# A change to a kernel

A Trainium2 kernel in raw Bass. Each change is traced through the code before it is run; then its result is given, and at the end why.

## The inputs

From the reference program:

~~~python
kernel_name = 'mk_gnn_ffn_d2_gnn_r8_1ed52c'
~~~

The reference program's inputs, by name, type and shape:

~~~text
x: float32 [6250, 256]
src: int32 [106250]
dst: int32 [106250]
edge_weight: float32 [106250]
L0_gnn_W6: float32 [256, 256]
L0_gnn_b6: float32 [256]
L0_gnn_W7: float32 [256, 256]
L0_gnn_b7: float32 [256]
L0_gnn_Wp: float32 [256, 256]
L0_gnn_bp: float32 [256]
L0_ffn_Wr: float32 [256, 8]
L0_ffn_br: float32 [8]
L0_ffn_W1: float32 [8, 256, 512]
L0_ffn_b1: float32 [8, 512]
L0_ffn_W2: float32 [8, 512, 256]
L0_ffn_b2: float32 [8, 256]
L0_ffn_gamma: float32 [256]
L0_ffn_beta: float32 [256]
L1_gnn_W1: float32 [256, 256]
L1_gnn_b1: float32 [256]
L1_gnn_W2: float32 [256, 256]
L1_gnn_b2: float32 [256]
L1_ffn_gate_w: float32 [256, 8]
L1_ffn_gate_b: float32 [8]
L1_ffn_w1: float32 [8, 256, 1024]
L1_ffn_b1: float32 [8, 1024]
L1_ffn_w2: float32 [8, 1024, 256]
L1_ffn_b2: float32 [8, 256]
~~~

## The kernel

This version passes the check below. Parts that the changes do not touch are left out, as marked.

~~~python
import concourse.bass as bass
from concourse import mybir
from contextlib import ExitStack
N = 6250
D = 256
NE = 106250
P = 128
NT = -(-N // P)
# ... lines 9 to 16 stand in the diff
ROW1 = D + 4
Q = 4
RS_ = 8
PX = (NT - 1) * D // (Q * ROW1)
ROUND = RS_ + PX
PXT = -(-PX * Q * ROW1 // D)
NB = -(-NE // (P * P))
# ... lines 24 to 30 stand in the diff
HIGH = NP // LOW
NPW = NP + W
# ... lines 33 to 36 left out
assert FIRST + LAP * NI + 4 + U <= NBT
NG = -(-NE // (P * P)) * P // Q
BK = 4
EC = NB * P
E0, F0 = 8, 512
E1, F1 = 8, 1024
# ... lines 43 to 52 stand in the diff
KS = 18
SL = KS * P
# ... lines 55 to 58 left out
UNITS = -(-NLT // 2)
PARTED = KS // 4 + 1
RK = 4
C3 = 3
NGK = 124
# ... lines 64 to 93 left out
class Count:
    def __init__(self, sem, base=0):
        self.sem, self.base, self.k, self.i, self.per = sem, base, 0, None, 0
# ... lines 97 to 111 left out
def gnn_ffn(nc, x, src, dst, edge_weight, W6, b6, W7, b7, Wp, bp, Wr, br, W1a, b1a, W2a, b2a, gamma, beta,
            G1, g1, G2, g2, gate_w, gate_b, w1, b1, w2, b2, out):
    f32, i32, u32, i16, bf16 = (mybir.dt.float32, mybir.dt.int32, mybir.dt.uint32, mybir.dt.int16, mybir.dt.bfloat16)
    ALU, ACT, AX, ENG = mybir.AluOpType, mybir.ActivationFunctionType, mybir.AxisListType, mybir.EngineType
    def ts(t, w):
        return bass.ds(t * w, w)
    def a_node(t):
        return t.with_bounds(min_val=0, max_val=N)
    tab1 = nc.dram_tensor("tab1", [NP, ROW1], f32).ap()
# ... lines 121 to 128 stand in the diff
    tab1_v = tab1.rearrange("(h l) d -> l h d", l=LOW)
    ctx = ExitStack()
    with ctx:
        def sb(name, shape, dt=f32):
            return ctx.enter_context(nc.sbuf_tensor(name, shape, dt))
        def sem(name):
            return ctx.enter_context(nc.semaphore(name))
        X = sb("X", [P, NT * D])
        ACC = sb("ACC", [P, (NT + 1) * D])
        WORK = sb("WORK", [P, 14912])
        SRC = sb("SRC", [P, EC], i32)
        DST = sb("DST", [P, EC])
        HSB = sb("HSB", [P, 8 * D])
        EW, NRM, BC = HSB[:, 0:EC], HSB[:, EC:2 * EC], HSB[:, 2 * EC:2 * EC + D]
        assert 2 * EC + D == 8 * D and KS == 18
        XIN = sb("XIN", [P, U * D])
# ... lines 145 to 152 left out
        TRI = sb("TRI", [P, P])
# ... lines 154 to 157 left out
        IDX = sb("IDX", [P, Q], i32)
        IOTA = sb("IOTA", [P, P], i16)
        VALID = sb("VALID", [P, NT])
        MV = sb("MV", [P, NT * 2])
        RS = sb("RS", [P, NT])
# ... lines 163 to 166 left out
        R7 = sb("R7", [P, U])
# ... lines 168 to 175 stand in the diff
        PRD = sb("PRD", [P, 4 * Q])
# ... lines 177 to 180 left out
        NMR = sb("NMR", [P, NT])
# ... lines 182 to 191 left out
        OPR = CNT
# ... lines 193 to 199 stand in the diff
        B1L = sb("B1L", [P, E1 * FC1])
        PSA = ctx.enter_context(nc.psum_tensor("PSA", [P, 8 * 512], f32))
        PS = [PSA[:, b * 512:(b + 1) * 512] for b in range(8)]
# ... lines 203 to 250 left out
        RSL, NEG = WORK[:, 13952:13953], WORK[:, 13953:13954]
# ... lines 252 to 293 left out
        LOH = [[WORK[:, o + k * P:o + (k + 1) * P].bitcast(bf16) for k in range(2)] for o in (D2, D3)]
        UNH = [[WORK[:, o + D + k * D:o + D + (k + 1) * D].bitcast(bf16) for k in range(2)] for o in (D2, D3)]
# ... lines 296 to 321 left out
        H1 = WORK[:, 0:FC1 * CAP]
        XT1 = WORK[:, 7824:7824 + KC * CAP]
        YS = WORK[:, 9780:9780 + 2 * RB * D]
        W1L = ACC[:, 0:2 * KC * F1]
        W2L = ACC[:, 4096:4096 + 2 * FC1 * D]
        RBF = ACC[:, 8192:8192 + 2 * RB * ROW1]
# ... lines 328 to 338 stand in the diff
        OH = WORK[:, GY:GY + NY]
        RESET = [WORK[:, GY + NY + k * 128:GY + NY + (k + 1) * 128] for k in range(2)]
        LG = WORK[:, GY + NY + 256:GY + NY + 256 + NT * EM]
        GZ = GY + NY + 256 + NT * EM
# ... lines 343 to 351 stand in the diff
        s_meta, s_metad, s_metal = sem("chunk_ends_ready"), sem("chunk_ends_stored"), sem("chunk_ends_loaded")
# ... lines 353 to 360 left out
        s_din, s_dibd = sem("incoming_degrees_ready"), sem("degrees_spread")
# ... lines 362 to 368 stand in the diff
        s_xin, s_xtp, s_xt = sem("tile_in"), sem("tile_transposed"), sem("transposed_tile_copied")
# ... lines 370 to 373 left out
        s_row = [sem(f"rows_gathered_{q}") for q in range(RS_)]
        s_rx = [sem(f"first_rows_or_token_rows_gathered_{q}") for q in range(PX)]
# ... lines 376 to 388 left out
        s_tt, s_ft = sem("sums_transposed"), sem("transposed_sums_copied")
# ... lines 390 to 393 left out
        s_v7, s_d7 = sem("variances_of_7"), sem("deviations_of_7")
# ... lines 395 to 411 stand in the diff
        block = ctx.enter_context(nc.Block())
# ... lines 413 to 419 stand in the diff
            n = BEGIN[layer] + g
# ... lines 421 to 423 left out
        TURNS = turn_of(1, NGR - 1) + 1
# ... lines 425 to 434 left out
        def wait_rows(engine, layer, g):
            if in_x(layer, g):
                engine.wait_ge(s_rx[slot_of(layer, g)], 16 * Q * (g // ROUND + 1))
            elif layer >= 2:
                k, q = late_turn(layer, g)
# ... lines 440 to 445 stand in the diff
            return v.rearrange("p (t e) -> p t e", e=E1)
        def by_block(v):
            return v.rearrange("p (c n) -> p c n", c=KC)
        def window_count(engine, g):
            return nc.values_load_multi_w_load_instructions(
                EXTRA[0:1, bass.ds(g, 1)], engines=(engine,), min_val=0, max_val=NP // W,
# ... lines 452 to 488 left out
        def group_of(i):
            return [i0 <= i < i1 for i0, i1 in GROUPS].index(True)
# ... lines 491 to 512 left out
        def _(sp):
# ... lines 514 to 578 left out
            for sb_t, dr in ((BA, b6), (BC, bp), (GAM, gamma), (BET, beta)):
                sp.dma_start(sb_t[:, :], dr.rearrange("(a d) -> a d", a=1).to_broadcast([P, D])).then_inc(s_par, 16)
            sp.dma_start(GBS[:, :], gate_b.rearrange("(a d) -> a d", a=1).to_broadcast([P, E1])).then_inc(s_par, 16)
            sp.dma_start(WRS[:, :].rearrange("p (k e) -> p k e", k=KC),
                         Wr.rearrange("(k p) e -> p k e", p=P)).then_inc(s_par, 16)
            sp.dma_start(GWS[:, :].rearrange("p (k e) -> p k e", k=KC)[:, :, 0:E1],
                         gate_w.rearrange("(k p) e -> p k e", p=P)).then_inc(s_par, 16)
            sp.dma_start(SM[0:1, 8:8 + E0], br.rearrange("(a e) -> a e", a=1)).then_inc(s_par, 16)
            with nc.allow_non_contiguous_dma(reason="256 elements, once"):
                sp.dma_start(B7C[:, :], b7.rearrange("(c p) -> p c", p=P)).then_inc(s_par, 16)
            store_table(TAB1, tab1)
# ... lines 590 to 599 stand in the diff
                        .then_inc(s_b1, 16)
            sp.wait_ge(s_din, 1)
            sp.dma_start(degrees_d, DEGROW[:, 0:NP]).then_inc(s_cst, 16)
            sp.wait_ge(s_cst, 16)
            sp.dma_start(DIB[:, 0:NP], degrees_d[0:1, :].to_broadcast([P, NP])).then_inc(s_dibd, 16)
            with nc.allow_non_contiguous_dma(reason="6272 elements, once"):
# ... lines 606 to 620 left out
            with sp.If(window_count(ENG.SP, NG + 1) > 0):
# ... lines 622 to 625 left out
                sp.dma_start(X[0:LAST, full * D:NT * D], x[full * P:N, :]).then_inc(s_rs, 16)
# ... lines 627 to 637 left out
            for k, e in enumerate(chosen):
                sp.dma_start(W2S[:, k * FC0 * D:(k + 1) * FC0 * D].rearrange("p (k f) -> p k f", k=FC0),
                             W2a[bass.ds(e, 1), :, :].rearrange("e (k p) f -> p (e k) f", p=P)).then_inc(s_fl, 16)
                sp.dma_start(B2P[:, k * D:(k + 1) * D], b2a[bass.ds(e, 1), :].to_broadcast([P, D])).then_inc(s_fl, 16)
# ... lines 642 to 650 left out
            for sb_t, dr in ((BA, g1), (BB, g2)):
                sp.dma_start(sb_t[:, :], dr.rearrange("(a d) -> a d", a=1).to_broadcast([P, D])).then_inc(s_w, 16)
# ... lines 653 to 667 left out
            def load_expert(e):
                k = e % 2
                sp.dma_start(W1L[:, k * KC * F1:(k + 1) * KC * F1].rearrange("p (k f) -> p k f", k=KC),
                             w1[e].rearrange("(k p) f -> p k f", p=P)).then_inc(s_lw[k], 16)
# ... lines 672 to 713 stand in the diff
            po.iota(BOUND.bitcast(i32), pattern=[[242, NGR]], base=-7 * 242, channel_multiplier=0).then_inc(s_const, 1)
            def gather_edges(layer, tab, width):
                for g in range(GROUPS_OF[layer]):
                    m = turn_of(layer, g)
                    if layer == 2 and g < RK:
                        po.wait_ge(s_free, 4 + BEGIN[2])
                    elif layer >= 2:
                        po.wait_ge(s_p, BEGIN[layer] + g - RK + 1)
# ... lines 722 to 729 left out
                    for k, rows in enumerate(rows_of(layer, g)):
                        c = Q * g + k
                        po.indirect_dma_start(
                            out=rows[:, 0:width], out_offset=None, in_=tab[:, :],
                            in_offset=bass.IndirectOffsetOnAxis(ap=SRC[:, c:c + 1].bitcast(u32), axis=0))\
# ... lines 735 to 740 left out
            def gather_wide(tab, width):
                with po.If(window_count(ENG.Pool, NG) > 0):
                    with po.Fori(0, NGR) as g:
                        with po.If(window_count(ENG.Pool, g) > 0):
                            hold(s_ri, po.snap(turn))
                            for k in range(Q):
                                po.indirect_dma_start(
                                    out=ROWS[k][:, 0:width], out_offset=None, in_=tab[:, :],
                                    in_offset=bass.IndirectOffsetOnAxis(ap=IDX[:, k:k + 1].bitcast(u32), axis=0))\
# ... lines 750 to 755 left out
            po.memset(DEGROW, 0.0).then_inc(s_accz, 1)
# ... lines 757 to 767 left out
            po.wait_ge(s_dost, 16)
# ... lines 769 to 777 left out
            gather_edges(2, tab3, D)
# ... lines 779 to 818 stand in the diff
        def _(pe):
            pe.wait_ge(s_const, 14)
# ... lines 821 to 978 left out
            def count_unit(layer, n):
# ... lines 980 to 983 left out
                low, units = LOH[i][n % 2], UNH[i][n % 2]
# ... lines 985 to 1162 left out
            sum_edges(3)
            def positions(j):
# ... lines 1165 to 1170 stand in the diff
                    .then_inc(s_cum, 1)
            def turn_sums(t):
                if t >= BK:
                    pe.wait_ge(s_ft, NT * 3 + t - BK + 1)
# ... lines 1175 to 1180 stand in the diff
            for t in range(NT):
                if t + BK - 1 < NT:
# ... lines 1183 to 1189 left out
                last.then_inc(s_u6, 1)
# ... lines 1191 to 1212 stand in the diff
                    if q >= 4:
# ... lines 1214 to 1221 left out
                for r in range(RB):
# ... lines 1223 to 1225 left out
                    if e or r >= BK:
                        pe.wait_ge(s_1y, RB * e + r - BK + 1)
                    for f in range(FC1):
                        if not r and f == FC1 - 1:
                            pe.wait_ge(s_1h, NU1 * (e + 1) - 1)
                        last = pe.matmul(PS[BK + r % BK][0:rows, 0:D],
                                         H1[:, f * CAP + r * P:f * CAP + r * P + rows],
# ... lines 1233 to 1240 stand in the diff
        @block.scalar
        def _(ac):
# ... lines 1243 to 1248 left out
            ac.dma_start(X[0:LAST, full * D:NT * D], x[full * P:N, :]).then_inc(s_x, 16)
            ac.wait_ge(s_const, 14)
            def deviation_of_batch(i, n):
                ac.wait_ge(s_vb, NI * n + i + 1)
                ac.activation(SD[:, U * i:U * (i + 1)].rearrange("p (t a) -> p t a", a=1),
                              MV[:, 2 * U * i:2 * U * (i + 1)].rearrange("p (t c) -> p t c", c=2)[:, :, 1:2],
                              ACT.Sqrt, bias=EPSL[:, :]).then_inc(s_sb, 1)
            def normalise_first(t):
                if t >= 2 * U and t % U == 0:
                    ac.wait_ge(s_stg, t - U)
                ac.activation(stage(t), X[:, t * D:(t + 1) * D], ACT.Identity, bias=NMR[:, t:t + 1],
                              scale=RS[:, t:t + 1]).then_inc(s_put, 1)
# ... lines 1261 to 1265 left out
            ac.activation(weight_columns[:, :, 1:2], ONE[:, 0:1].rearrange("p (c a) -> p c a", a=1)
                          .to_broadcast([P, NC, 1]), ACT.Copy).then_inc(s_ewo, 1)
            for b in range(NBT):
# ... lines 1269 to 1271 left out
                for j in range(HB - PB):
                    k, c = b % 2 * HB + j, HB * b + j
                    last = ac.activation(LOWW[:, k * LOW:(k + 1) * LOW], LO[:, k * LOW:(k + 1) * LOW], ACT.Copy,
                                         scale=EW[:, c:c + 1])
# ... lines 1276 to 1468 left out
            def copy_last(t):
                if t >= BK:
                    ac.wait_ge(s_u6, t - BK + 1)
                ac.wait_ge(s_tt, NT * 3 + t + 1)
                ac.activation(FT[t % BK], slot_f(t), ACT.Copy).then_inc(s_ft, 1)
            def square(t):
                ac.wait_ge(s_a6, t + 1)
                if t >= 2:
                    ac.wait_ge(s_vb, NI * 3 + t - 1)
                ac.activation(SQD[t % 2], X[:, t * D:(t + 1) * D], ACT.Square, bias=LG[:, t * EM + E1:(t + 1) * EM],
                              accum_out=SSQ[:, t:t + 1]).then_inc(s_vb, 1)
                if t % U == U - 1:
                    i = t // U
# ... lines 1482 to 1495 stand in the diff
                ac.activation(TA[:, a:b], TA[:, a:b], ACT.Exp).then_inc(s_eo, 1)
            for g in range(NGK):
# ... lines 1498 to 1500 left out
                for k in gates_of(g):
                    n, turn = divmod(k, 3)
                    if turn == 1 and n < NT + KC:
                        ac.wait_ge(s_lt, n + 1)
                        if n >= 2:
                            ac.wait_ge(s_gate, n - 1)
                        ac.activation(XG[n % 2], slot_n(n), ACT.Copy).then_inc(s_lc, 1)
            ac.wait_ge(s_gate, NT + KC + 1)
            ac.activation(LG, PS[6][:, 0:NT * EM], ACT.Copy).then_inc(s_lc, 1)
            for c in range(KC):
                ac.activation(WG[:, c * DG + D:(c + 1) * DG], slot_g(NT + c), ACT.Copy).then_inc(s_lc, 1)
            ac.activation(GSUM[:, :], slot_g(NT + KC), ACT.Copy).then_inc(s_lc, 1)
            for t in range(BK - 1):
                copy_last(t)
            for t in range(NT):
# ... lines 1516 to 1518 left out
                    square(t - 1)
# ... lines 1520 to 1532 stand in the diff
                    if e and r == 0:
                        ac.wait_ge(s_1u, NU1 * e)
                    rows = min(P, CAP - r * P)
# ... lines 1536 to 1541 stand in the diff
                    ac.wait_ge(s_b1, 16 * E1)
                for q in range(NU1):
                    f, h0, hn = q // 2, (q % 2) * HALF, (HALF, CAP - HALF)[q % 2]
                    ac.wait_ge(s_1u, NU1 * e + q + 1)
# ... lines 1546 to 1551 stand in the diff
                ve.wait_ge(s_dv, dve.now())
# ... lines 1553 to 1570 left out
            ve.memset(E_SRC[:, (NB - 1) * P:NB * P], N - 1).then_inc(s_pad, 1)
            ve.memset(E_DST[:, (NB - 1) * P:NB * P], N).then_inc(s_pad, 1)
# ... lines 1573 to 1836 left out
            def wide_group(layer, g, whole):
                extra = window_count(ENG.DVE, g)
                with ve.If(extra > 0):
                    base = a_node(first_node(g))
# ... lines 1841 to 1845 left out
                    up, low = nc.values_load_multi_w_load_instructions(
# ... lines 1847 to 2044 left out
            def wide_degrees():
                with ve.If(window_count(ENG.DVE, NG) > 0):
                    with ve.Fori(0, NGR) as g:
                        extra = window_count(ENG.DVE, g)
                        with ve.If(extra > 0):
                            base = a_node(first_node(g))
# ... lines 2051 to 2122 left out
            def add_to_mean(t):
                scale = RSL if t == NT - 1 else RS[:, t:t + 1]
# ... lines 2125 to 2437 left out
            def list_first():
                lists = by_pair(PAIRS_S)[:, 0:2 * UNITS, :]
                nodes, codes = EW[:, 0:2 * UNITS], EW[:, 2 * UNITS:4 * UNITS]
                whole, places = (NRM[:, k * UNITS:(k + 2) * UNITS].bitcast(i32) for k in (0, 2))
# ... lines 2442 to 2601 left out
            def stage_third(i):
                tk = slice(U * i, U * (i + 1))
# ... lines 2604 to 2677 left out
            def prepare_gating(g):
# ... lines 2679 to 2686 left out
                ve.wait_ge(s_nid, 2)
# ... lines 2688 to 2693 left out
                for k in range(2):
                    ends = RESET[k][:, 0:E1 * (U * (k + 1) + 1)].rearrange("p (e s) -> p s e", e=E1)[:, 0:1, :]
# ... lines 2696 to 2703 stand in the diff
            def by_tile(v, t0, t1):
                return v[:, t0 * E1:t1 * E1].rearrange("p (t e) -> p t e", e=E1)
            def by_logit(t0, t1):
                return LG[:, t0 * EM:t1 * EM].rearrange("p (t e) -> p t e", e=EM)
            def spread(v, t0, t1):
                return v[:, t0:t1].rearrange("p (t a) -> p t a", a=1).to_broadcast([P, t1 - t0, E1])
            def choose(j):
                t0, t1 = (U * i for i in GROUPS[j])
                ve.wait_ge(s_n6, GROUPS[j][1])
# ... lines 2713 to 2724 left out
                ve.tensor_tensor(ta, lg, spread(MX, t0, t1), ALU.subtract).then_inc(s_ei, 1)
# ... lines 2726 to 2735 left out
                if t1 == NT:
                    step(ve.tensor_tensor(oh, oh, spread(VALID, t0, t1), ALU.mult))
                    settle()
                ve.tensor_tensor_scan(counts_of(CUM, j), RESET[(t1 - t0) // U - 1][:, 0:E1 * (t1 - t0 + 1)],
# ... lines 2740 to 2747 stand in the diff
                ve.tensor_tensor(counts_of(CU, j), gate_of(j)[:, 256:256 + E1 * (t1 - t0 + 1)],
                                 counts_of(OH, j), ALU.mult).then_inc(s_pos, 1)
                settle()
                if t1 < NT:
                    ve.tensor_copy(ends_of(OH, j + 1, 0), ends_of(CUM, j, t1 - t0))
                step(ve.reciprocal(PRB[:, tk], SE[:, tk]))
# ... lines 2754 to 2774 stand in the diff
                step(ve.reciprocal(RS[:, tk], SD[:, tk]))
# ... lines 2776 to 2789 stand in the diff
                if not t:
                    ve.wait_ge(s_lc, NT + KC + 4)
                x_t, lg_t = X[:, t * D:(t + 1) * D], LG[:, t * EM:(t + 1) * EM]
                step(ve.scalar_tensor_tensor(lg_t, slot_6(t)[:, D:DG], DINV[:, t:t + 1], lg_t, ALU.mult, ALU.add))
                ve.scalar_tensor_tensor(x_t, slot_6(t)[:, 0:D], DINV[:, t:t + 1], x_t, ALU.mult, ALU.add)\
# ... lines 2795 to 2836 stand in the diff
                    step(ve.tensor_scalar(YM[0:rows], v, 0.0, 0.0, ALU.mult, ALU.is_equal))
                    settle()
                    step(ve.tensor_tensor(c, c, o, ALU.mult))
# ... lines 2840 to 2847 stand in the diff
        'L1_ffn_w2', 'L1_ffn_b2']
# ... lines 2849 to 2863 left out
~~~

## The check

Each version is built for the chip and then run in the instruction-level simulator with its race detector on. The run must end, and the outputs must be finite and agree with the reference within bounds. A version can fail by a data race, a semaphore race, a deadlock, NaN or inf, wrong values, a read of memory that it has not written, or a refusal by the build. The simulator fills memory that was never written with NaN and refuses most reads of bytes that still belong to an earlier tile.

## Change 1, to the kernel above

~~~diff
--- before.py
+++ after.py
@@ -9,8 +9,6 @@
 NP = NT * P
 LAST = N - (NT - 1) * P
 U = 7
-VR = 4
-RL = 4 * U
 GROUPS = ((0, 2), (2, 4), (4, 5), (5, 6), (6, 7))
 NI = NT // U
 KC = D // P
@@ -24,7 +22,6 @@
 NC = -(-(-(-NE // P)) // 16) * 16
 NGR = NC // Q
 AHEAD = 4
-BEHIND = 5
 UP, DOWN = 2, 4
 W = 64
 LOW = 64
@@ -43,10 +40,9 @@
 FC0, FC1 = F0 // P, F1 // P
 CAP = -(-(5 * N) // (4 * E1))
 RB = -(-CAP // P)
-LASTR = CAP - (RB - 1) * P
 HALF = (CAP + 1) // 2
-DUMP = E1 * CAP
-CLEAR = -(-DUMP // (16 * P))
+BLOCKS = E1 * RB
+AT_ONCE = 2 * RB
 GT = U * P
 EM = E1 + 1
 DG = D + EM
@@ -121,8 +117,7 @@
     tab2 = nc.dram_tensor("tab2", [NP, D], f32).ap()
     tab3 = nc.dram_tensor("tab3", [NP, D], f32).ap()
     tab4 = nc.dram_tensor("tab4", [NP, D], f32).ap()
-    slots_x = nc.dram_tensor("slots_x", [DUMP + NP, ROW1], f32).ap()
-    before_y = nc.dram_tensor("before_y", [NP, D], f32).ap()
+    before_y = nc.dram_tensor("before_y", [NP, ROW1], f32).ap()
     meta_d = nc.dram_tensor("meta_d", [2, EC], f32).ap()
     degrees_d = nc.dram_tensor("degrees_d", [3, NP], f32).ap()
     ends_d = nc.dram_tensor("ends_d", [P, NC], f32).ap()
@@ -168,8 +163,7 @@
         NR7 = sb("NR7", [P, U])
         SSQ = sb("SSQ", [P, NT])
         NRV = sb("NRV", [P, NT])
-        IDS = sb("IDS", [P, NT], i32)
-        IDB = sb("IDB", [P, 2 * RB], i32)
+        IDB = sb("IDB", [P, BLOCKS], i32)
         DIE = sb("DIE", [P, 4 * Q])
         DIX = sb("DIX", [P, Q])
         DRX = sb("DRX", [P, Q])
@@ -193,7 +187,7 @@
         LOOPS = sb("LOOPS", [P, NT])
         OFFW = sb("OFFW", [P, 1])
         THR = sb("THR", [P, 1])
-        FILL = sb("FILL", [P, ROW1])
+        FILL = sb("FILL", [P, P])
         GBS = sb("GBS", [P, E1])
         GSUM = sb("GSUM", [P, EM])
         B1S = sb("B1S", [P, 2 * FC0])
@@ -328,11 +322,10 @@
         B2L = [GAM, BET]
         YV, YC, YE = ([XT[:, (3 * k + n) * D:(3 * k + n + 1) * D] for k in range(2)] for n in range(3))
         YM = XT[:, 6 * D:7 * D].bitcast(i32)
-        WGT = MV[:, 0:2 * RB]
         NX = NT * E1
         G0 = 8960 + BK * D
         PA, E8, E8I = (WORK[:, G0 + k * NX:G0 + (k + 1) * NX] for k in range(3))
-        MX, SE, PRB, IXF, POS, KEP, SLT, DMP, NIDI, NID, DMN = (
+        MX, SE, PRB, IXF, POS, KEP, SLT, SLH, NIDI, NID, SLL = (
             WORK[:, G0 + 3 * NX + k * 64:G0 + 3 * NX + k * 64 + NT] for k in range(11))
         NY = E1 * (NT + len(GROUPS))
         GY = G0 + 3 * NX + 11 * 64
@@ -343,9 +336,13 @@
         TA, CU, CUM = (WORK[:, GZ + o:GZ + o + n] for o, n in ((0, NX), (NX, NY), (NX + NY, NY)))
         SQD = [WORK[:, GZ + NX + 2 * NY + k * D:GZ + NX + 2 * NY + (k + 1) * D] for k in range(2)]
         assert GZ <= 13120 and GZ + NX + 2 * NY + 2 * D <= 14912
-        RING = [WORK[:, u * ROW1:(u + 1) * ROW1] for u in range(RL)]
-        RINGS = WORK[:, 0:RL * ROW1].rearrange("p (u d) -> p u d", d=ROW1)
-        assert RL * ROW1 <= 8960
+        SLOT_LOW = [WORK[:, k * 2 * U * P:(k + 1) * 2 * U * P] for k in range(2)]
+        SLOT_NODE = [WORK[:, (4 * U + k * U) * P:(4 * U + (k + 1) * U) * P] for k in range(2)]
+        NUMBERS = WORK[:, 6 * U * P:6 * U * P + P]
+        NODES, NONE = (WORK[:, 6 * U * P + P + k * BLOCKS:6 * U * P + P + (k + 1) * BLOCKS] for k in range(2))
+        SCALES = WORK[:, 6 * U * P + P + 2 * BLOCKS:6 * U * P + P + 2 * BLOCKS + 4 * NT]
+        SLI = [WORK[:, 6144 + k * 64:6144 + k * 64 + NT].bitcast(i32) for k in range(3)]
+        assert 2 * BLOCKS == P and 6 * U * P + P + 2 * BLOCKS + 4 * NT <= 6144
         s_pad, s_const = sem("pads_set"), sem("constants_ready")
         s_x, s_e, s_w, s_par = sem("x_loaded"), sem("edges_loaded"), sem("weights_loaded"), sem("parameters_loaded")
         s_ef, s_et, s_es = sem("edges_as_floats"), sem("edges_transposed"), sem("edge_columns_ready")
@@ -362,7 +359,7 @@
         s_cst, s_cld = sem("counts_stored"), sem("count_columns_loaded")
         s_ewo, s_nmx = sem("weights_and_ones"), sem("negative_means_ready")
         s_hg, s_slo = sem("weighted_onehots_from_gpsimd"), sem("low_parts_ready")
-        s_dost, s_accz, s_zf = sem("degree_column_stored"), sem("sums_cleared"), sem("slots_cleared")
+        s_dost, s_accz = sem("degree_column_stored"), sem("sums_cleared")
         s_sz = sem("first_sums_cleared")
         s_vb, s_sb = sem("variances_of_batch"), sem("deviations_of_batch")
         s_run, s_tot = sem("running_sums_ready"), sem("totals_and_route_logits")
@@ -395,17 +392,17 @@
         s_sq, s_nr = sem("squares_ready"), sem("lengths_ready")
         s_gate, s_pos = sem("rows_times_gate"), sem("positions_read")
         s_n6 = sem("last_scales")
-        s_nrm, s_lt, s_lc = sem("rows_normalised"), sem("old_rows_transposed"), sem("old_rows_copied")
+        s_z, s_lt, s_lc = sem("block_normalised"), sem("old_rows_transposed"), sem("old_rows_copied")
         s_b1 = sem("second_biases_loaded")
         s_nid = sem("numbers_ready")
         s_ei, s_eo = sem("gate_exp_input"), sem("gate_exp_done")
-        s_oh, s_cum, s_ix = sem("choices_ready"), sem("positions_summed"), sem("slots_known")
-        s_sct = [sem(f"batches_scattered_{k}") for k in range(RL // U)]
+        s_oh, s_cum, s_hot = sem("choices_ready"), sem("positions_summed"), sem("slot_onehots_ready")
+        s_idp, s_ida, s_xe = sem("slots_filled"), sem("slot_nodes_added"), sem("node_scales_ready")
         s_lw = [sem(f"expert_loaded_{k}") for k in range(2)]
         s_1t, s_1x, s_1u = sem("rows_transposed"), sem("rows_copied"), sem("up1_product")
         s_1h, s_1d, s_1y = sem("hidden1_ready"), sem("down1_product"), sem("y_taken")
         s_ys = [sem(f"blocks_scattered_{k}") for k in range(2)]
-        s_xg, ALL_RX = s_rx[0:U], 16 * Q * 2
+        s_xg = s_rx[0:RB] + s_row
         s_idb, s_sum, s_out, s_by = sem("tokens_known"), sem("block_final"), sem("out_stored"), sem("rows_stored")
         s_dv = sem("vector_steps")
         dve = Count(s_dv)
@@ -413,7 +410,6 @@
         TAB1, TAB2, TAB3, TAB4 = range(4)
         NU = 2 * FC0 * 2
         NU1 = FC1 * 2
-        PARTS = ((0, RB - 1, P), (RB - 1, RB, LASTR))
         def in_x(layer, g):
             return layer == 0 and g < 2 * ROUND and g % ROUND >= RS_
         def turn_of(layer, g):
@@ -440,6 +436,16 @@
                 engine.wait_ge(s_row[q], 16 * Q * (len(range(q, TURNS, RS_)) + k + 1))
             else:
                 engine.wait_ge(s_row[slot_of(layer, g)], 16 * Q * (turn_of(layer, g) // RS_ + 1))
+        def rows_of_block(n):
+            return min(P, CAP - n % RB * P)
+        def block_of(n):
+            k = n % AT_ONCE
+            return RBF[0:rows_of_block(n), k * ROW1:(k + 1) * ROW1]
+        def block_landed(engine, n):
+            k, before = n % AT_ONCE, 2
+            if k >= RB:
+                before = len(range(k - RB, TURNS, RS_)) + (len(range(k - RB, 2 * NGK, RK)) if k - RB < RK else 0)
+            engine.wait_ge(s_xg[k], 16 * Q * before + 16 * (n // AT_ONCE + 1))
         def per_tile(v, width):
             return v.rearrange("p (t a) -> p t a", a=1).to_broadcast([P, NT, width])
         def by_expert(v):
@@ -590,10 +596,6 @@
             sp.wait_ge(s_deg, 1)
             sp.dma_start(tab1_v[:, :, D:ROW1], DOX[:, :].rearrange("p (h c) -> p h c", c=4)).then_inc(s_dost, 16)
             sp.dma_start(ends_d, DST[:, 0:NC]).then_inc(s_metad, 16)
-            sp.wait_ge(s_const, 14)
-            for k in range(CLEAR):
-                sp.dma_start(slots_x[k * 16 * P:(k + 1) * 16 * P, :].rearrange("(t p) d -> p t d", p=P),
-                             FILL[:, :].rearrange("p (a d) -> p a d", a=1).to_broadcast([P, 16, ROW1])).then_inc(s_zf, 16)
             with nc.allow_non_contiguous_dma(reason="8192 elements, once"):
                 for e in range(E1):
                     sp.dma_start(B1L[:, e * FC1:(e + 1) * FC1], b1[e].rearrange("(f p) -> p f", p=P))\
@@ -672,42 +674,44 @@
                 sp.dma_start(W2L[:, k * FC1 * D:(k + 1) * FC1 * D].rearrange("p (k f) -> p k f", k=FC1),
                              w2[e].rearrange("(k p) f -> p k f", p=P)).then_inc(s_lw[k], 16)
                 sp.dma_start(B2L[k][:, :], b2[e:e + 1, :].to_broadcast([P, D])).then_inc(s_lw[k], 16)
+            def store_scales(j):
+                t0, t1 = (U * i for i in GROUPS[j])
+                sp.wait_ge(s_xe, j + 1)
+                with nc.allow_non_contiguous_dma(reason="four scalars of each node, once"):
+                    sp.dma_start(before_y[t0 * P:t1 * P, D:ROW1].rearrange("(t p) c -> p t c", p=P),
+                                 SCALES[:, 4 * t0:4 * t1].rearrange("p (t c) -> p t c", c=4)).then_inc(s_by, 16)
             for i in range(NI):
                 sp.wait_ge(s_a6, U * (i + 1))
                 r0, r1 = U * i, min(U * (i + 1), full)
-                sp.dma_start(before_y[U * i * P:U * (i + 1) * P, :].rearrange("(t p) d -> p t d", p=P),
+                sp.dma_start(before_y[U * i * P:U * (i + 1) * P, 0:D].rearrange("(t p) d -> p t d", p=P),
                              X[:, U * i * D:U * (i + 1) * D].rearrange("p (t d) -> p t d", d=D)).then_inc(s_by, 16)
                 sp.dma_start(out[r0 * P:r1 * P, :].rearrange("(t p) d -> p t d", p=P),
                              X[:, r0 * D:r1 * D].rearrange("p (t d) -> p t d", d=D)).then_inc(s_out, 16)
+                for j, (i0, i1) in enumerate(GROUPS):
+                    if i == i1:
+                        store_scales(j)
             sp.dma_start(out[full * P:N, :], X[0:LAST, full * D:NT * D]).then_inc(s_out, 16)
             sp.wait_ge(s_tt, 4 * NT)
             load_expert(0)
-            for k in range(RL // U):
-                sp.wait_ge(s_sct[k], 16 * U * len(range(k, NI, RL // U)))
+            store_scales(len(GROUPS) - 1)
             for e in range(E1):
                 k = e % 2
                 if e >= 2:
                     sp.wait_ge(s_1y, RB * (e - 1))
                 if e:
                     load_expert(e)
-                for r0, r1, rows in PARTS:
-                    sp.dma_start(RBF[0:rows, (k * RB + r0) * ROW1:(k * RB + r1) * ROW1]
-                                 .rearrange("p (r d) -> p r d", d=ROW1),
-                                 slots_x[e * CAP + r0 * P:e * CAP + (r1 - 1) * P + rows, :]
-                                 .rearrange("(r p) d -> p r d", p=rows)).then_inc(s_lw[k], 16)
         @block.gpsimd
         def _(po):
             for tile, value in ((IDN, 0.0), (ONE, 1.0), (EPSL, EPS_LN), (EPSD, EPS_DEG), (ZERO, 0.0), (VALID, 1.0)):
                 po.memset(tile[:, :], value).then_inc(s_const, 1)
-            po.memset(FILL[:, 0:D], 0.0).then_inc(s_const, 1)
-            po.memset(FILL[:, D:ROW1], float(N)).then_inc(s_const, 1)
+            po.memset(FILL[:, :], 0.0).then_inc(s_const, 2)
             po.memset(DIB_END, 0.0).then_inc(s_const, 1)
             po.memset(GWS[:, :].rearrange("p (k e) -> p k e", k=KC)[:, :, E1:EM], -1.0 / D).then_inc(s_const, 1)
             po.iota(IOTA[:, :], pattern=[[1, P]], base=0, channel_multiplier=0).then_inc(s_const, 1)
             po.wait_ge(s_const, 11)
             po.affine_select(out=IDN[:, :], in_=IDN[:, :], compare_op=ALU.not_equal, fill=1.0, base=0,
                              pattern=[[-1, P]], channel_multiplier=1).then_inc(s_const, 1)
-            po.affine_select(out=TRI[:, :], in_=FILL[:, 0:P], compare_op=ALU.is_ge, fill=-1.0, base=0,
+            po.affine_select(out=TRI[:, :], in_=FILL[:, :], compare_op=ALU.is_ge, fill=-1.0, base=0,
                              pattern=[[1, P]], channel_multiplier=-1).then_inc(s_const, 1)
             po.affine_select(out=VALID[:, NT - 1:NT], in_=VALID[:, NT - 1:NT], compare_op=ALU.is_ge, fill=0.0,
                              base=LAST - 1, pattern=[[0, 1]], channel_multiplier=-1).then_inc(s_const, 1)
@@ -779,40 +783,30 @@
             gather_wide(tab3, D)
             table_stored(TAB4)
             po.wait_ge(s_sums, 3)
-            po.iota(NIDI.bitcast(i32), pattern=[[P, NT]], base=0, channel_multiplier=1).then_inc(s_nid, 1)
+            po.iota(NIDI.bitcast(i32), pattern=[[P, NT]], base=1, channel_multiplier=1).then_inc(s_nid, 1)
             po.iota(E8I.bitcast(i32), pattern=[[0, NT], [1, E1]], base=0, channel_multiplier=0).then_inc(s_nid, 1)
             gather_edges(3, tab4, D)
             gather_wide(tab4, D)
-            po.wait_ge(s_zf, 16 * CLEAR)
-            for t in range(NT):
-                po.wait_ge(s_ix, group_of(t // U) + 1)
-                if t % U >= VR:
-                    po.wait_ge(s_nrm, (U - VR) * (t // U) + t % U - VR + 1)
-                po.indirect_dma_start(
-                    out=slots_x[:, :], out_offset=bass.IndirectOffsetOnAxis(ap=IDS[:, t:t + 1].bitcast(u32), axis=0),
-                    in_=RING[t % RL], in_offset=None).then_inc(s_sct[t % RL // U], 16)
-            def tokens(n):
-                rows = min(P, CAP - n % RB * P)
-                col = n // RB % 2 * RB + n % RB
-                return rows, bass.IndirectOffsetOnAxis(ap=IDB[0:rows, col:col + 1].bitcast(u32), axis=0)
-            po.wait_ge(s_by, 16 * NI)
+            def nodes_of(n):
+                return bass.IndirectOffsetOnAxis(ap=IDB[0:rows_of_block(n), n:n + 1].bitcast(u32), axis=0)
+            def gather_block(n):
+                po.indirect_dma_start(out=block_of(n), out_offset=None, in_=before_y[:, :], in_offset=nodes_of(n))\
+                    .then_inc(s_xg[n % AT_ONCE], 16)
+            po.wait_ge(s_tt, 4 * NT)
+            po.wait_ge(s_by, 16 * (NI + len(GROUPS)))
+            po.wait_ge(s_idb, 1)
+            for n in range(AT_ONCE):
+                gather_block(n)
             po.wait_ge(s_out, 16 * (NI + 1))
-            for n in range(E1 * RB + BEHIND):
-                if n < E1 * RB:
-                    rows, which = tokens(n)
-                    po.wait_ge(s_idb, n // RB + 1)
-                    if n >= U:
-                        po.wait_ge(s_sum, n - U + 1)
-                    po.indirect_dma_start(out=XIN[0:rows, n % U * D:(n % U + 1) * D], out_offset=None,
-                                          in_=before_y[:, :], in_offset=which).then_inc(s_xg[n % U], 16)
-                if n >= BEHIND:
-                    m = n - BEHIND
-                    rows, which = tokens(m)
-                    col = m // RB % 2 * RB + m % RB
-                    po.wait_ge(s_sum, m + 1)
-                    po.indirect_dma_start(out=out[:, :], out_offset=which, in_=YS[0:rows, col * D:(col + 1) * D],
-                                          in_offset=None, bounds_check=N - 1, oob_is_err=False)\
-                        .then_inc(s_ys[m // RB % 2], 16)
+            for n in range(BLOCKS):
+                col = n % AT_ONCE
+                po.wait_ge(s_sum, n + 1)
+                po.indirect_dma_start(out=out[:, :], out_offset=nodes_of(n),
+                                      in_=YS[0:rows_of_block(n), col * D:(col + 1) * D],
+                                      in_offset=None, bounds_check=N - 1, oob_is_err=False)\
+                    .then_inc(s_ys[n // RB % 2], 16)
+                if n + AT_ONCE < BLOCKS:
+                    gather_block(n + AT_ONCE)
             for k in range(2):
                 po.wait_ge(s_ys[k], 16 * RB * (E1 // 2))
         @block.tensor
@@ -1165,6 +1159,7 @@
                 a, b = 0, E1 * (U * (GROUPS[j][1] - GROUPS[j][0]) + 1)
                 if j:
                     pe.wait_ge(s_pos, j)
+                    pe.wait_ge(s_ida, j)
                 pe.wait_ge(s_oh, j + 1)
                 pe.matmul(gate_of(j)[:, 256:256 + b - a], TRI[:, :], counts_of(OH, j), start=True, stop=False)
                 pe.matmul(gate_of(j)[:, 256:256 + b - a], ONE[:, :], counts_of(CUM, j), start=False, stop=True)\
@@ -1175,6 +1170,15 @@
                 for c in range(KC):
                     last = pe.transpose(slot_f(t)[:, c * P:(c + 1) * P], sums(t)[:, c * P:(c + 1) * P], IDN[:, :])
                 last.then_inc(s_tt, 1)
+            def fill_slots(j):
+                pe.wait_ge(s_hot, j + 1)
+                if j:
+                    pe.wait_ge(s_ida, j)
+                n = U * (GROUPS[j][1] - GROUPS[j][0])
+                for u in range(n):
+                    last = pe.matmul(PS[3][:, 0:BLOCKS], SLOT_LOW[j % 2][:, u * P:(u + 1) * P],
+                                     SLOT_NODE[j % 2][:, u * BLOCKS:(u + 1) * BLOCKS], start=(u == 0), stop=(u == n - 1))
+                last.then_inc(s_idp, 1)
             pe.wait_ge(s_lc, NT + KC + 4)
             for t in range(BK - 1):
                 turn_sums(t)
@@ -1191,22 +1195,28 @@
                 for j, (i0, i1) in enumerate(GROUPS):
                     if t == U * i1 + 4:
                         positions(j)
+                    if t == U * i1 + 9:
+                        fill_slots(j)
+            fill_slots(len(GROUPS) - 2)
             positions(len(GROUPS) - 1)
+            fill_slots(len(GROUPS) - 1)
             pe.wait_ge(s_a6, NT)
             def turn_block(e, r):
-                k, rows = e % 2, min(P, CAP - r * P)
+                n = RB * e + r
+                rows, z = rows_of_block(n), n % U * D
+                pe.wait_ge(s_z, n + 1)
                 if r >= BK:
-                    pe.wait_ge(s_1x, RB * e + r - BK + 1)
+                    pe.wait_ge(s_1x, n - BK + 1)
                 for c in range(KC):
                     last = pe.transpose(PS[r % BK][:, c * P:c * P + rows],
-                                        RBF[0:rows, (k * RB + r) * ROW1 + c * P:(k * RB + r) * ROW1 + (c + 1) * P],
+                                        XIN[0:rows, z + c * P:z + (c + 1) * P],
                                         IDN[0:rows, 0:rows])
                 last.then_inc(s_1t, 1)
-            pe.wait_ge(s_lw[0], 80)
             for r in range(RB):
                 turn_block(0, r)
             for e in range(E1):
                 k = e % 2
+                pe.wait_ge(s_lw[k], 48 * (e // 2 + 1))
                 pe.wait_ge(s_1x, RB * (e + 1))
                 for q in range(NU1):
                     f, h0, hn = q // 2, (q % 2) * HALF, (HALF, CAP - HALF)[q % 2]
@@ -1233,8 +1243,6 @@
                                          W2L[:, (k * FC1 + f) * D:(k * FC1 + f + 1) * D],
                                          start=(f == 0), stop=(f == FC1 - 1))
                     last.then_inc(s_1d, 1)
-                    if not r and e + 1 < E1:
-                        pe.wait_ge(s_lw[1 - k], 80 * ((e + 1) // 2 + 1))
                     for v in range(r + 1 if r else 0, min(r + 2, RB)):
                         if e + 1 < E1:
                             turn_block(e + 1, v)
@@ -1482,14 +1490,6 @@
                     ac.wait_ge(s_vb, NI * 3 + t + 1)
                     ac.activation(SD[:, U * i:U * (i + 1)], SSQ[:, U * i:U * (i + 1)], ACT.Sqrt, bias=EPSL[:, :],
                                   scale=1.0 / D).then_inc(s_sb, 1)
-            def normalise(t):
-                i, u = divmod(t, U)
-                if u == VR:
-                    ac.wait_ge(s_n6, i + 1)
-                    if U * i >= RL:
-                        ac.wait_ge(s_sct[U * i % RL // U], 16 * U * (U * i // RL))
-                ac.activation(RING[t % RL][:, 0:D], X[:, t * D:(t + 1) * D], ACT.Identity, bias=NMR[:, t:t + 1],
-                              scale=RS[:, t:t + 1]).then_inc(s_nrm, 1)
             def exponents(j):
                 a, b = U * GROUPS[j][0] * E1, U * GROUPS[j][1] * E1
                 ac.wait_ge(s_ei, j + 1)
@@ -1520,13 +1520,17 @@
                 for j, (i0, i1) in enumerate(GROUPS):
                     if t == U * i1 + 3:
                         exponents(j)
-                if t >= U:
-                    for u in ((), (), (), (4,), (5,), (6,), ())[t % U]:
-                        normalise(t // U * U - U + u)
             square(NT - 1)
-            for t in range(NT - U + VR, NT):
-                normalise(t)
             exponents(len(GROUPS) - 1)
+            def normalise_block(n):
+                block_landed(ac, n)
+                if n >= U:
+                    ac.wait_ge(s_1t, n - U + 1)
+                block = block_of(n)
+                ac.activation(XIN[0:rows_of_block(n), n % U * D:(n % U + 1) * D], block[:, 0:D], ACT.Identity,
+                              bias=block[:, D + 1:D + 2], scale=block[:, D:D + 1]).then_inc(s_z, 1)
+            for n in range(BK):
+                normalise_block(n)
             for e in range(E1):
                 for r in range(RB):
                     ac.wait_ge(s_1t, RB * e + r + 1)
@@ -1536,6 +1540,8 @@
                     ac.activation(by_block(XT1)[:, :, r * P:r * P + rows],
                                   by_block(PS[r % BK][:, 0:D])[:, :, 0:rows], ACT.Copy)\
                         .then_inc(s_1x, 1)
+                    if r + BK < RB:
+                        normalise_block(RB * e + r + BK)
                 if e:
                     ac.wait_ge(s_1d, RB * e)
                 else:
@@ -1546,6 +1552,8 @@
                     ac.activation(H1[:, f * CAP + h0:f * CAP + h0 + hn],
                                   PS[q % 4][:, 0:hn], ACT.Relu, bias=B1L[:, e * FC1 + f:e * FC1 + f + 1])\
                         .then_inc(s_1h, 1)
+                    if e + 1 < E1 and q % 4 == 3:
+                        normalise_block(RB * (e + 1) + q // 4)
         @block.vector
         def _(ve):
             def settle():
@@ -2696,8 +2704,6 @@
                     step(ve.memset(ends, 0.0))
                 settle()
                 step(ve.tensor_scalar(PA, E8, -1.0, float(E1), ALU.mult, ALU.add))
-                step(ve.tensor_scalar(DMP, NID, float(DUMP), None, ALU.add))
-                step(ve.tensor_scalar(DMN, NID, float(DUMP + 1), None, ALU.add))
                 settle()
             sum_edges(3, prepare_gating)
             ve.wait_ge(s_xb, NT)
@@ -2740,8 +2746,10 @@
                                       counts_of(OH, j), 0.0, ALU.mult, ALU.add).then_inc(s_oh, 1)
             def place_tokens(j):
                 t0, t1 = (U * i for i in GROUPS[j])
-                u0 = t0 % RL
-                tk = slice(t0, t1)
+                n, tk = t1 - t0, slice(t0, t1)
+                whole, high, low = (v[:, tk] for v in SLI)
+                low_of, node_of = (v[j % 2][:, 0:n * w].rearrange("p (t m) -> p t m", m=w)
+                                   for v, w in ((SLOT_LOW, P), (SLOT_NODE, BLOCKS)))
                 ve.wait_ge(s_eo, j + 1)
                 step(ve.tensor_reduce(SE[:, tk], by_tile(TA, t0, t1), AX.X, ALU.add))
                 ve.wait_ge(s_cum, j + 1)
@@ -2754,21 +2762,42 @@
                 ve.wait_ge(s_pos, j + 1)
                 step(ve.tensor_reduce(POS[:, tk], chosen_of(CU, j), AX.X, ALU.add))
                 settle()
+                step(ve.tensor_scalar(SLT[:, tk], POS[:, tk], -1.0, None, ALU.add))
                 step(ve.tensor_scalar(KEP[:, tk], POS[:, tk], float(CAP), None, ALU.is_le))
-                step(ve.scalar_tensor_tensor(SLT[:, tk], IXF[:, tk], float(CAP), POS[:, tk], ALU.mult, ALU.add))
-                ve.tensor_copy(RINGS[:, u0:u0 + t1 - t0, D:D + 1], NID[:, tk].rearrange("p (t a) -> p t a", a=1))
-                step(ve.tensor_copy(RINGS[:, u0:u0 + t1 - t0, D + 1:D + 2],
-                                    PRB[:, tk].rearrange("p (t a) -> p t a", a=1)))
-                settle()
+                of_node = SCALES.rearrange("p (t c) -> p t c", c=4)
+                for c, v in enumerate((RS, NMR, PRB, NID)):
+                    last = ve.tensor_copy(of_node[:, t0:t1, c:c + 1], v[:, tk].rearrange("p (t a) -> p t a", a=1))
+                last.then_inc(s_xe, 1)
+                settle()
+                step(ve.tensor_copy(whole, SLT[:, tk]))
+                step(ve.tensor_tensor(KEP[:, tk], KEP[:, tk], NID[:, tk], ALU.mult))
+                settle()
+                step(ve.tensor_scalar(low, whole, P - 1, None, ALU.bitwise_and))
+                step(ve.tensor_scalar(high, whole, 7, None, ALU.arith_shift_right))
                 if t1 == NT:
                     step(ve.tensor_tensor(KEP[:, tk], KEP[:, tk], VALID[:, tk], ALU.mult))
-                step(ve.tensor_tensor(SLT[:, tk], SLT[:, tk], DMN[:, tk], ALU.subtract))
-                settle()
-                step(ve.tensor_tensor(SLT[:, tk], SLT[:, tk], KEP[:, tk], ALU.mult))
-                settle()
-                step(ve.tensor_tensor(SLT[:, tk], SLT[:, tk], DMP[:, tk], ALU.add))
-                settle()
-                ve.tensor_copy(IDS[:, tk], SLT[:, tk]).then_inc(s_ix, 1)
+                settle()
+                step(ve.tensor_copy(SLL[:, tk], low))
+                step(ve.tensor_copy(SLH[:, tk], high))
+                settle()
+                step(ve.scalar_tensor_tensor(SLH[:, tk], IXF[:, tk], float(RB), SLH[:, tk], ALU.mult, ALU.add))
+                if j >= 2:
+                    ve.wait_ge(s_idp, j - 1)
+                def against(count, numbers):
+                    return (NUMBERS[:, 0:count].rearrange("p (a m) -> p a m", a=1).to_broadcast([P, n, count]),
+                            numbers[:, tk].rearrange("p (t a) -> p t a", a=1).to_broadcast([P, n, count]))
+                step(ve.tensor_tensor(low_of, *against(P, SLL), ALU.is_equal))
+                settle()
+                step(ve.tensor_tensor(node_of, *against(BLOCKS, SLH), ALU.is_equal))
+                settle()
+                ve.tensor_tensor(node_of, node_of, against(BLOCKS, KEP)[1], ALU.mult).then_inc(s_hot, 1)
+            def take_nodes(j):
+                ve.wait_ge(s_idp, j + 1)
+                if j:
+                    ve.wait_ge(s_ida, j)
+                    ve.tensor_tensor(NODES, NODES, PS[3][:, 0:BLOCKS], ALU.add).then_inc(s_ida, 1)
+                else:
+                    ve.tensor_copy(NODES, PS[3][:, 0:BLOCKS]).then_inc(s_ida, 1)
             def scales(i):
                 tk = slice(U * i, U * (i + 1))
                 ve.wait_ge(s_sb, 3 * NI + i + 1)
@@ -2776,14 +2805,8 @@
                 settle()
                 ve.tensor_tensor(NMR[:, tk].rearrange("p (t a) -> p t a", a=1), by_logit(U * i, U * (i + 1))[:, :, E1:EM],
                                  RS[:, tk].rearrange("p (t a) -> p t a", a=1), ALU.mult).then_inc(s_n6, 1)
-            def normalise(t):
-                i, u = divmod(t, U)
-                if not u:
-                    ve.wait_ge(s_n6, i + 1)
-                    if U * i >= RL:
-                        ve.wait_ge(s_sct[U * i % RL // U], 16 * U * (U * i // RL))
-                step(ve.tensor_scalar(RING[t % RL][:, 0:D], X[:, t * D:(t + 1) * D], RS[:, t:t + 1], NMR[:, t:t + 1],
-                                      ALU.mult, ALU.add))
+            step(ve.tensor_copy(NUMBERS, IOTA[:, :]))
+            settle()
             for t in range(NT):
                 i, u = divmod(t, U)
                 ve.wait_ge(s_u6, t + 1)
@@ -2795,42 +2818,38 @@
                     .then_inc(s_a6, 1)
                 if u == 2 and i:
                     scales(i - 1)
-                if i and u in (3, 4):
-                    for v in (2 * u - 6, 2 * u - 5):
-                        normalise(U * (i - 1) + v)
                 for j, (i0, i1) in enumerate(GROUPS):
                     if t == U * i1 + 2:
                         choose(j)
                     if t == U * i1 + 5:
                         place_tokens(j)
+                    if t == U * i1 + 10:
+                        take_nodes(j)
+            take_nodes(len(GROUPS) - 2)
             scales(NI - 1)
             choose(len(GROUPS) - 1)
-            for t in range(NT - U, NT - U + VR):
-                normalise(t)
             place_tokens(len(GROUPS) - 1)
-            def tokens_of(e):
+            take_nodes(len(GROUPS) - 1)
+            ve.wait_ge(s_ida, len(GROUPS))
+            step(ve.tensor_scalar(NONE, NODES, 0.0, float(N + 1), ALU.is_equal, ALU.mult))
+            settle()
+            step(ve.scalar_tensor_tensor(NODES, NODES, -1.0, NONE, ALU.add, ALU.add))
+            settle()
+            ve.tensor_copy(IDB[:, :], NODES).then_inc(s_idb, 1)
+            for e in range(E1):
                 k = e % 2
-                ve.wait_ge(s_lw[k], 80 * (e // 2 + 1))
+                ve.wait_ge(s_lw[k], 48 * (e // 2 + 1))
                 if e >= 2:
                     ve.wait_ge(s_ys[k], 16 * RB * (e // 2))
-                blocks = RBF[:, k * RB * ROW1:(k + 1) * RB * ROW1].rearrange("p (r d) -> p r d", d=ROW1)
-                for into, c in ((IDB, D), (WGT, D + 1)):
-                    col = into[:, k * RB:(k + 1) * RB].rearrange("p (r a) -> p r a", a=1)
-                    for r0, r1, rows in PARTS:
-                        last = ve.tensor_copy(col[0:rows, r0:r1, :], blocks[0:rows, r0:r1, c:c + 1])
-                last.then_inc(s_idb, 1)
-            for e in range(E1):
-                k = e % 2
-                tokens_of(e)
                 for r in range(RB):
                     n = e * RB + r
-                    rows, col = min(P, CAP - r * P), k * RB + r
+                    rows, col, block = rows_of_block(n), k * RB + r, block_of(n)
                     y, v, c, o = (a[0:rows] for a in (YS[:, col * D:(col + 1) * D], YV[n % 2], YC[n % 2], YE[n % 2]))
                     ve.wait_ge(s_1d, n + 1)
                     ve.tensor_tensor(y, PS[BK + r % BK][0:rows, 0:D], B2L[k][0:rows, :], ALU.add).then_inc(s_1y, 1)
-                    ve.wait_ge(s_idb, e + 1)
+                    block_landed(ve, n)
                     ve.wait_ge(s_1y, n + 1)
-                    step(ve.tensor_scalar(v, y, WGT[0:rows, col:col + 1], None, ALU.mult))
+                    step(ve.tensor_scalar(v, y, block[:, D + 2:D + 3], None, ALU.mult))
                     settle()
                     ve.tensor_scalar(c, v, -1e4, 1e4, ALU.max, ALU.min)
                     ve.tensor_tensor(o, v, v, ALU.is_equal)
@@ -2840,8 +2859,7 @@
                     settle()
                     step(ve.copy_predicated(c, YM[0:rows], v))
                     settle()
-                    ve.wait_ge(s_xg[n % U], ALL_RX + 16 * (n // U + 1))
-                    ve.tensor_tensor(y, XIN[0:rows, n % U * D:(n % U + 1) * D], c, ALU.add).then_inc(s_sum, 1)
+                    ve.tensor_tensor(y, block[:, 0:D], c, ALU.add).then_inc(s_sum, 1)
 _INS = ['x', 'src', 'dst', 'edge_weight', 'L0_gnn_W6', 'L0_gnn_b6', 'L0_gnn_W7', 'L0_gnn_b7', 'L0_gnn_Wp', 'L0_gnn_bp',
         'L0_ffn_Wr', 'L0_ffn_br', 'L0_ffn_W1', 'L0_ffn_b1', 'L0_ffn_W2', 'L0_ffn_b2', 'L0_ffn_gamma', 'L0_ffn_beta',
         'L1_gnn_W1', 'L1_gnn_b1', 'L1_gnn_W2', 'L1_gnn_b2', 'L1_ffn_gate_w', 'L1_ffn_gate_b', 'L1_ffn_w1', 'L1_ffn_b1',
~~~

### Trace

1. Inventory, in diff order.
 - Constants: `VR`, `RL`, `BEHIND`, `LASTR`, `DUMP`, `CLEAR` go. `BLOCKS = E1*RB` and `AT_ONCE = 2*RB` come.
 - DRAM: `slots_x` goes; `before_y` becomes [NP, 260].
 - SBUF: `IDS` goes, `IDB` becomes [P, 64] and `FILL` [P, P].
 - WORK: the ring gives way to `SLOT_LOW`, `SLOT_NODE`, `NUMBERS`, `NODES`, `NONE`, `SCALES`, `SLI`.
 - Semaphores: `s_zf`, `s_nrm`, `s_ix`, `s_sct` go; `s_z`, `s_hot`, `s_idp`, `s_ida`, `s_xe` come. `s_xg` is now `s_rx[0:8] + s_row`.
 - SP: slot clearing and block loads go; `store_scales` comes.
 - Pool: the constants change, `NIDI` starts at 1, the slot scatter goes, blocks are gathered into `RBF`.
 - PE: `fill_slots` uses PS[3]; `turn_block` reads `XIN`.
 - ACT: `normalise` becomes `normalise_block`.
 - DVE: `place_tokens`, `take_nodes` and the last loop are rewritten.

2. Sizes. NT = 49, NP = 6272, CAP = ceil(31250/32) = 977, RB = 8, last block 81 rows, BLOCKS = 64, AT_ONCE = 16. `RBF` is ACC 8192..12352, inside 12800. In WORK, `SLOT_LOW` is 0..3584, `SLOT_NODE` 3584..5376 (14*64 = 896 each), `NUMBERS` 5376..5504, `NODES` and `NONE` to 5632, `SCALES` to 5828 and `SLI` 6144..6321. All lie within the old ring (28*260 = 7280). SBUF shrinks.

3. Constants. `po.wait_ge(s_const, 11)` counts 6 + 2 + 1 + 1 + 1 = 11, so the single memset of `FILL` with increment 2 keeps the total. The Trainium skill's overview says compute semaphores increment by 1; no printed builder check refuses 2, so a small build risk stays open. `TRI` reads exactly [P, P].

4. Removed `sp.wait_ge(s_const, 14)`: the nearby SP transfers are `B1L`, which no constant touches, and the degrees, behind `s_din`. The clearing that read `FILL` is gone as well.

5. Is `NUMBERS` written too early? It is written before t = 0, whereas the ring reached those columns later. DVE has by then passed `sum_edges(3, prepare_gating)` and `ve.wait_ge(s_xb, NT)`. DVE consuming the last edge products would put PE's reads of layer 3 operands behind it. The layout of `XG` and of the layer 3 rows is left out, so this stays a residual risk, not a finding.

6. Slot arithmetic. `SLT` = POS-1, low = slot & 127, high = slot >> 7, `SLH` = expert*8 + high. A dropped token has KEP = 0, so a high value beyond its expert adds nothing. A pad has POS = 0, slot -1, and VALID zeroes KEP. `KEP*NID` carries node+1. PE computes low-one-hot transposed times node-one-hot: a [128, 64] table with node+1 in each used slot. The end step gives node for used slots and 0-1+6251 = 6250 = N for empty ones. N is a legal `before_y` row, and `bounds_check=N - 1` drops its scatter. Empty slots thus carry a pad row instead of zeros; its own token's result is discarded. Pad rows of X were already stored and routed; nothing printed makes them non-finite.

7. DVE hazards in `place_tokens`. `whole` and KEP are settled before low/high; SLL and SLH before the product; `low_of` settles before `node_of`; `node_of` settles before its in-place multiply, which raises `s_hot`. So both matmul operands are complete at `s_hot`. Reuse by j%2: `ve.wait_ge(s_idp, j - 1)` covers fill j-2.

8. PS[3]. Does `positions(j)` collide with `take_nodes(j-1)`? `pe.wait_ge(s_ida, j)` is added there, which suits a gate bank equal to PS[3]. `fill_slots(j)` waits `s_hot` j+1, which follows DVE's gate read (`s_pos`), and `s_ida` j. Each accumulation group ends before the next starts, so the bank-wide clearing at `start` harms none. `slot_f` and `slot_6` are left out; their banks cannot be checked.

9. Deadlock in the tile loop. GROUPS ends are 2, 4, 5, 6, 7.
 - j=0: choose 16, positions 18, place 19, fill 23, take 24.
 - j=1: 30, 32, 33, 37, 38.
 - j=2: 37, 39, 40, 44, 45. Positions at 39 needs `s_ida` 2, from DVE t = 38, which needs only PE t = 38.
 - j=3: 44, 46, 47. Fill 51 and take 52 exceed 48, so `fill_slots(len(GROUPS) - 2)` and its `take_nodes` run after the loop, once.
 - j=4: PE waits `s_ida` 4, and DVE does take 3 before choose 4. No cycle.

10. `SCALES`. RS and PRB are settled and NMR is covered by `s_n6`. SP stores j at i = 2, 4, 5, 6, after `s_a6` 21, 35, 42, 49, while places run at t = 19, 33, 40, 47; the last store waits `s_xe` 5. Seven plus five stores give 192, exactly `16 * (NI + len(GROUPS))`. The Trainium skill's DMA page warns that intermediate counts prove nothing; here the wait is for the full total.

11. Gather counts. For k < 8, `s_rx` holds 2 uses of Q gathers, base 128, as the old `ALL_RX`. For k >= 8 the base is the early turns plus, for four slots, 62 late turns: the formula `wait_rows` uses, provided layers 2 and 3 have NGK groups each (left out). Gather n+16 follows `s_sum` n+1, so two never share a slot in flight.

12. `RBF` reuse. ACC is free at `s_tt` 196. Block n is read by ACT (then `s_z`, PE, `s_1d`) and by DVE up to the add that raises `s_sum`. Gather n+16 waits that. Scatter after the bulk `out` stores: `po.wait_ge(s_out, 16 * (NI + 1))` remains before the first.

13. `XIN` has 7 slots; `normalise_block(n)` waits `s_1t` n-6, the transpose of n-7. Expert phase: prologue 0..3, then r = 0..3 normalise 4..7, and q = 3, 7, 11, 15 normalise the next expert's 0..3. PE turns v = 4 at r = 3, needing ACT's first copy of the next expert, which of the turns needs only v = 0. Blocks 16..19 are needed in expert 1's up phase; expert 0's sums do not wait on that. At the end, blocks 60..63 are normalised in expert 7's r loop. No cycle.

14. `H1` (WORK 0..7816) overlays the new buffers. ACT reaches it after a gather, which follows `s_idb` (NODES read) and the full `s_by` (SCALES stored). PE's fills precede `s_ida`. This closes.

15. Experts' weights: three transfers make 48 per load; PE and DVE both wait `48 * (e // 2 + 1)`; reload waits `s_1y` 8(e-1). Removed token loads leave no reader. Columns match: RS at D, NMR at D+1, PRB at D+2.

16. Weighing: nothing fails on the printed lines. The riskiest new access is PS[3] shared by slot filling and gate positions, closed by `pe.wait_ge(s_ida, j)` and `s_hot`. Residual doubts are the early `NUMBERS` write, hidden bank assignment and the increment of 2. A pass is the forecast.

Verdict before the run: it passes the check (chance of passing: 77 in 100).

### Result

The version passed the check. It also gave the right result on a Trainium2 chip.

## Why change 1 passed

A near version failed with a data race:

~~~text
PsumBankConflict: PSUM bank conflict (core 0): DVE READ(PSA) and the earlier PE WRITE(PSA) both use PSUM bank 3, partitions 0-31, and nothing orders them: the earlier instruction is PE instruction #13402 and engine DVE is only synchronized with PE instructions through #13400.
Prior Instruction I-29618 :  PE Matmult out=[dt.float32@PSA_set+1792:[[4096, 128], [1, 64]]] in=[dt.float32@WORK_set+14057:[[14912, 128], [1, 64]], dt.float32@ONE_set:[[128, 128], [1, 128]]] start_tensor_calc=False stop_tensor_calc=True tile_size=(128, 128) tile_position=(0, 0)  update:S[positions_summed]++1
[cut]
~~~

From that version to this one (the hunks that bear on the fault; 3 others are left out):

~~~diff
--- before.py
+++ after.py
@@ -1160,4 +1160,5 @@
                 if j:
                     pe.wait_ge(s_pos, j)
+                    pe.wait_ge(s_ida, j)
                 pe.wait_ge(s_oh, j + 1)
                 pe.matmul(gate_of(j)[:, 256:256 + b - a], TRI[:, :], counts_of(OH, j), start=True, stop=False)
@@ -2823,9 +2824,9 @@
                     if t == U * i1 + 5:
                         place_tokens(j)
-                    if t == U * i1 + 11:
+                    if t == U * i1 + 10:
                         take_nodes(j)
+            take_nodes(len(GROUPS) - 2)
             scales(NI - 1)
             choose(len(GROUPS) - 1)
-            take_nodes(len(GROUPS) - 2)
             place_tokens(len(GROUPS) - 1)
             take_nodes(len(GROUPS) - 1)
~~~

The place that could most easily have broken is PSUM bank 3. `fill_slots(j)` sums into `PS[3][:, 0:BLOCKS]` and `take_nodes(j)` reads it on DVE. In the near version's message, `positions_summed` is written at `PSA_set+1792`, that is 3*512 + 256, so the gate sums there lie in the same bank. Disjoint columns do not help: the Trainium skill's PSUM page says two engines must not use one bank and quadrant at once.

Without `pe.wait_ge(s_ida, j)`, `positions(j)` waits on `s_pos` and `s_oh` only. From j = 2 on, neither says that DVE has taken the nodes of group j-1. At the tail, the near version runs `choose` before `take_nodes(len(GROUPS) - 2)`. `s_oh` can therefore release the last `positions` while that read is pending.

The message fits: 64 columns is a one-batch group, the writer is #13402, and DVE is synchronized only through #13400. The operand address names the group. By the printed layout `CUM` starts at WORK column 13817, so 14057 is 240 columns in, which is 8*(28 + 2), the start of group 2 when each group before it takes E1*(its tiles + 1) columns, the packing that the size `NY` implies. The writer is thus the second matmul of `positions(2)`, and the pair is the loop one: in the near version `positions(2)` and `take_nodes(1)` both stand at t = 39, and nothing orders that read against that write. The tail pair has the same gap but is not the one reported.

In the passing version PE waits for `s_ida` first. The wait can be met: `take_nodes(1)` now runs at t = 38 and needs `fill_slots(1)` from t = 37, and at the tail PE issues `fill_slots(3)` before `positions(4)`, and `take_nodes(3)` needs no later PE work than that fill.

The trace in hindsight. Step 8 decided it: it asked whether `positions(j)` meets `take_nodes(j-1)` in one bank and closed this with the added `s_ida` wait. Step 9 showed that the wait makes no cycle.



Step 8 inferred the gate bank, since `gate_of` is left out; the near version's message confirms bank 3 for a one-batch group. Step 5 (early `NUMBERS`) and step 11 (groups in layers 2 and 3) also rested on left-out lines.

The pass settles, in the simulator, the early `NUMBERS` write, and settles that the build accepts `.then_inc(s_const, 2)`. The correct chip run agrees, though one run does not prove every ordering.

To carry over. When a change puts a new matmul result into a PSUM bank that other matmuls also write, check for each later writer, unless the read of the earlier result already waits for that writer, a wait on the completed read of the earlier result, by bank and not by column, and check that the reader does not itself need a writer that waits for it.
